# Own-channel product moved from ScalarE to GpSimd through an SBUF buffer, with the per-slot order of work on ScalarE, VectorE and TensorE rearranged and the projections issued earlier

A Trainium2 kernel in raw Bass, reviewed for correctness before it was run.

## The reference

~~~python
import numpy as np
import jax
import jax.numpy as jnp
def _softmax(x, axis=-1):
    return jax.nn.softmax(x, axis=axis)
def _gelu(x):
    return jax.nn.gelu(x, approximate=True)
def _silu(x):
    return jax.nn.silu(x)
def _sigmoid(x):
    return jax.nn.sigmoid(x)
def _layernorm(x, axis=-1, eps=1e-5):
    m = jnp.mean(x, axis=axis, keepdims=True)
    v = jnp.var(x, axis=axis, keepdims=True)
    return (x - m) / jnp.sqrt(v + eps)
def _scatter_add(tgt, idx, src, axis=0):
    return tgt.at[idx].add(src)
def _segment_sum(src, seg, n):
    return jax.ops.segment_sum(src, seg, n)
kernel_name = 'mk_conv_seq_d1_conv_nchw256_f40d03'
def setup_inputs(seed: int = 0):
    np.random.seed(seed)
    _w = jnp.asarray
    def _rec_inputs():
        import jax
        import jax.numpy as jnp
        _gk = jax.random.key(seed)
        x = 7.22e-05 + 1 * jax.random.normal(jax.random.fold_in(_gk, 1), (16, 256, 64, 32), jnp.float32)
        return x
    x = _rec_inputs()
    def _L0_conv_setup():
        import jax, jax.numpy as jnp
        import numpy as np
        B, C, H, W = (16, 256, 64, 32)
        HID = C // 8
        NEG = -9000000000000000.0
        def _spatial_adj(h, w):
            ii, jj = np.meshgrid(np.arange(h), np.arange(w), indexing='ij')
            pi, pj = (ii.reshape(-1), jj.reshape(-1))
            di = np.abs(pi[:, None] - pi[None, :])
            dj = np.abs(pj[:, None] - pj[None, :])
            return (di <= 1) & (dj <= 1) & ~((di == 0) & (dj == 0))
        def _channel_adj(c):
            i = np.arange(c)
            return np.abs(i[:, None] - i[None, :]) == 1
        def _bn_relu(y, g, b, m, v):
            inv = g / jnp.sqrt(v + 1e-05)
            return jax.nn.relu(y * inv[:, None, None] + (b - m * inv)[:, None, None])
        key = jax.random.key(seed)
        ks = jax.random.split(key, 12)
        return {'x': jax.random.normal(ks[0], (B, C, H, W), dtype=jnp.float32), 'wa': jax.random.normal(ks[1], (HID, C), dtype=jnp.float32) * 0.05, 'ga': jax.random.uniform(ks[2], (HID,), dtype=jnp.float32) + 0.5, 'ba': jax.random.normal(ks[3], (HID,), dtype=jnp.float32) * 0.1, 'ma': jnp.zeros((HID,), dtype=jnp.float32), 'va': jnp.ones((HID,), dtype=jnp.float32), 'ws': jax.random.normal(ks[4], (HID, C), dtype=jnp.float32) * 0.05, 'gs': jax.random.uniform(ks[5], (HID,), dtype=jnp.float32) + 0.5, 'bs': jax.random.normal(ks[6], (HID,), dtype=jnp.float32) * 0.1, 'ms': jnp.zeros((HID,), dtype=jnp.float32), 'vs': jnp.ones((HID,), dtype=jnp.float32), 'gama': jax.random.uniform(ks[7], (1,), dtype=jnp.float32)}
    _L0_conv_all = _L0_conv_setup()
    _L0_conv_in = {k: v for k, v in _L0_conv_all.items() if k in ('wa', 'ga', 'ba', 'ma', 'va', 'ws', 'gs', 'bs', 'ms', 'vs', 'gama', )}
    del _L0_conv_all
    return {
        "x": x,
        "L0_conv_wa": _L0_conv_in["wa"],
        "L0_conv_ga": _L0_conv_in["ga"],
        "L0_conv_ba": _L0_conv_in["ba"],
        "L0_conv_ma": _L0_conv_in["ma"],
        "L0_conv_va": _L0_conv_in["va"],
        "L0_conv_ws": _L0_conv_in["ws"],
        "L0_conv_gs": _L0_conv_in["gs"],
        "L0_conv_bs": _L0_conv_in["bs"],
        "L0_conv_ms": _L0_conv_in["ms"],
        "L0_conv_vs": _L0_conv_in["vs"],
        "L0_conv_gama": _L0_conv_in["gama"],
    }
def reference(x, L0_conv_wa, L0_conv_ga, L0_conv_ba, L0_conv_ma, L0_conv_va, L0_conv_ws, L0_conv_gs, L0_conv_bs, L0_conv_ms, L0_conv_vs, L0_conv_gama):
    import jax
    import jax.numpy as jnp
    def _L0_conv_ref(x, wa, ga, ba, ma, va, ws, gs, bs, ms, vs, gama):
        import jax, jax.numpy as jnp
        import numpy as np
        B, C, H, W = (16, 256, 64, 32)
        HID = C // 8
        NEG = -9000000000000000.0
        def _spatial_adj(h, w):
            ii, jj = np.meshgrid(np.arange(h), np.arange(w), indexing='ij')
            pi, pj = (ii.reshape(-1), jj.reshape(-1))
            di = np.abs(pi[:, None] - pi[None, :])
            dj = np.abs(pj[:, None] - pj[None, :])
            return (di <= 1) & (dj <= 1) & ~((di == 0) & (dj == 0))
        def _channel_adj(c):
            i = np.arange(c)
            return np.abs(i[:, None] - i[None, :]) == 1
        def _bn_relu(y, g, b, m, v):
            inv = g / jnp.sqrt(v + 1e-05)
            return jax.nn.relu(y * inv[:, None, None] + (b - m * inv)[:, None, None])
        b, c, h, w = x.shape
        n = h * w
        adj = jnp.asarray(_spatial_adj(h, w))
        cadj = jnp.asarray(_channel_adj(c))
        alpha = _bn_relu(jnp.einsum('bchw,oc->bohw', x, wa), ga, ba, ma, va)
        sigma = _bn_relu(jnp.einsum('bchw,oc->bohw', x, ws), gs, bs, ms, vs)
        xf = x.reshape(b, c, n)
        af = alpha.reshape(b, -1, n)
        sf = sigma.reshape(b, -1, n)
        att = jnp.einsum('bkn,bkm->bnm', af, sf)
        att = jax.nn.softmax(jnp.where(adj, att, NEG), axis=2)
        h_s = jnp.einsum('bnm,bcm->bcn', att, xf).reshape(b, c, h, w)
        Gc = jnp.einsum('bcn,bdn->bcd', xf, xf)
        catt = jax.nn.softmax(jnp.where(cadj, Gc, NEG), axis=2)
        h_p = jnp.einsum('bcd,bdn->bcn', catt, xf).reshape(b, c, h, w)
        h_prime = jax.nn.elu(h_s + h_p)
        return (1.0 - gama) * x + gama * h_prime
    def _gn(v, G=32, eps=1e-5):
        B_, C_, H_, W_ = v.shape
        g = v.reshape(B_, G, C_ // G, H_, W_)
        m = jnp.mean(g, axis=(2, 3, 4), keepdims=True)
        s = jnp.var(g, axis=(2, 3, 4), keepdims=True)
        return ((g - m) / jnp.sqrt(s + eps)).reshape(v.shape)
    def _ln_c(v, eps=1e-6):
        m = jnp.mean(v, axis=1, keepdims=True)
        s = jnp.var(v, axis=1, keepdims=True)
        return (v - m) / jnp.sqrt(s + eps)
    def _ln_t(v, eps=1e-5):
        m = jnp.mean(v, axis=-1, keepdims=True)
        s = jnp.var(v, axis=-1, keepdims=True)
        return (v - m) / jnp.sqrt(s + eps)
    def _to_tokens(v):
        B_, C_, H_, W_ = v.shape
        return v.reshape(B_, C_, H_ * W_).transpose(0, 2, 1)
    def _from_tokens(t, like):
        B_, C_, H_, W_ = like.shape
        return t.transpose(0, 2, 1).reshape(B_, C_, H_, W_)
    x = _L0_conv_ref(x, L0_conv_wa, L0_conv_ga, L0_conv_ba, L0_conv_ma, L0_conv_va, L0_conv_ws, L0_conv_gs, L0_conv_bs, L0_conv_ms, L0_conv_vs, L0_conv_gama)
    return x
_drawn_inputs = setup_inputs
def setup_inputs(seed=0):
    import zlib
    import numpy as np
    out = dict(_drawn_inputs(seed))
    spreads = {'L0_conv_ma': (0.0, 0.1),
     'L0_conv_va': (1.0, 0.6),
     'L0_conv_ms': (0.0, 0.3),
     'L0_conv_vs': (1.0, 0.594)}
    factors = {}
    for name, (base, spread) in spreads.items():
        noise = np.random.default_rng([zlib.crc32(name.encode()), seed]).standard_normal(out[name].shape)
        drawn = base * np.exp(spread * noise) if base else spread * noise
        out[name] = jnp.asarray(drawn.astype(out[name].dtype))
    for name, factor in factors.items():
        out[name] = (out[name] * factor).astype(out[name].dtype)
    return out
~~~

## The kernel before

This version passed the check below.

~~~python
from contextlib import ExitStack
import concourse.bass as bass
from concourse import mybir
B, C, H, W = 16, 256, 64, 32
HID = C // 8
P = 128
HALF = C // P
N = H * W
QUARTERS = P // HID
QR = H // QUARTERS
QN = QR * W
WIN = 4 * W
KEYS = WIN // 2
GROUPS = N // WIN
GQ = GROUPS // QUARTERS
STEPS = B * QUARTERS
XBUFS = 3
BLENDS = 4
NEG = -9000000000000000.0
BAND = HID + 1
SHIFT = 64
EDGE, HALO = 128, 384
SPREAD = 112
NEARS = 4 * 16
C_ID, C_DOWN = 0, P
C_BAND = 2 * P
C_END = C_BAND + 3 * BAND
C_MASK = C_END + 4
MASKS = 6 * WIN
C_ALL = C_MASK + MASKS
V_GAMA, V_ONE, V_MINUS = 8, 9, 10
def graph_attention(nc, x, w_t, vectors, constants, out):
    fp32, bf16 = mybir.dt.float32, mybir.dt.bfloat16
    ALU = mybir.AluOpType
    ACT = mybir.ActivationFunctionType
    AX = mybir.AxisListType
    x_img = x.rearrange("b (p h) r w -> b p h (r w)", h=HALF)
    out_img = out.rearrange("b (p h) r w -> b p h (r w)", h=HALF)
    ctx = ExitStack()
    with ctx:
        def sb(name, shape, dt=fp32):
            return ctx.enter_context(nc.sbuf_tensor(name, shape, dt))
        def bank(name):
            return ctx.enter_context(nc.psum_tensor(name, [P, 512], fp32))
        def sem(name):
            return ctx.enter_context(nc.semaphore(name))
        xs = [sb(f"x{j}", [P, HALF, N + 2 * W]) for j in range(XBUFS)]
        near = [sb(f"near{j}", [P, HALF, N]) for j in range(2)]
        upper = [sb(f"upper{j}", [P, GROUPS + 1, C]) for j in range(2)]
        const = sb("const", [P, C_ALL])
        ident_b = sb("ident_b", [P, P], bf16)
        mask_b = sb("mask_b", [P, MASKS], bf16)
        wt = sb("wt", [P, HALF, 2 * HID])
        vec = sb("vec", [P, 11])
        bn = sb("bn", [P, 8, 2])
        mix = sb("mix", [P, 2])
        query = [sb(f"query{j}", [P, QN]) for j in range(2)]
        key = [sb(f"key{j}", [P, QN + 2 * W]) for j in range(2)]
        neg_max = [sb(f"neg_max{i}", [P, GQ]) for i in range(2)]
        row_sum = [sb(f"row_sum{i}", [P, GQ]) for i in range(2)]
        row_inv = [sb(f"row_inv{i}", [P, GQ]) for i in range(2)]
        probs = [sb(f"probs{i}", [P, GQ, WIN]) for i in range(2)]
        probs_t = [sb(f"probs_t{i}", [P, GQ * P]) for i in range(2)]
        band = sb("band", [P, 3, BAND])
        gram = sb("gram", [P, 3])
        gram_e = sb("gram_e", [P, 2, 2])
        pair_max = sb("pair_max", [P, 2])
        gram_d = sb("gram_d", [P, 2, 2])
        gram_x = sb("gram_x", [P, 2, 2])
        pair_sum = sb("pair_sum", [P, 2])
        pair_inv = sb("pair_inv", [P, 2])
        catt = sb("catt", [P, 2, 2])
        elu = [sb(f"elu{i}", [P, HALF, QN]) for i in range(2)]
        blend = [sb(f"blend{i}", [P, HALF, QN]) for i in range(BLENDS)]
        xp = bank("xp")
        score = bank("score")
        et = bank("et")
        gb = bank("gb")
        z = [[bank(f"z{i}{h}") for h in range(HALF)] for i in range(2)]
        const_in = sem("const_in")
        ident_in = sem("ident_in")
        x_in = [[sem(f"x_in{j}{q}") for q in range(QUARTERS)] for j in range(XBUFS)]
        near_in = [[sem(f"near_in{j}{q}") for q in range(QUARTERS)] for j in range(2)]
        stored = [sem(f"stored{i}") for i in range(BLENDS)]
        pads_done = sem("pads_done")
        near_zero = sem("near_zero")
        casts_done = sem("casts_done")
        bn_step = sem("bn_step")
        bn_var = sem("bn_var")
        bn_root = sem("bn_root")
        bn_done = sem("bn_done")
        z_open = sem("z_open")
        xt_done = sem("xt_done")
        xt_out = sem("xt_out")
        query_done = sem("query_done")
        query_out = sem("query_out")
        key_done = sem("key_done")
        key_out = sem("key_out")
        halo_done = sem("halo_done")
        halo_out = sem("halo_out")
        score_done = sem("score_done")
        max_done = sem("max_done")
        exp_done = sem("exp_done")
        inv_done = sem("inv_done")
        norm_done = sem("norm_done")
        pt_done = sem("pt_done")
        pt_out = sem("pt_out")
        gram_done = sem("gram_done")
        gram_step = sem("gram_step")
        gram_side = sem("gram_side")
        shift_done = sem("shift_done")
        gram_ready = sem("gram_ready")
        gram_exp = sem("gram_exp")
        catt_done = sem("catt_done")
        product_done = sem("product_done")
        mix_done = sem("mix_done")
        z_half = sem("z_half")
        z_done = sem("z_done")
        ez_done = sem("ez_done")
        elu_done = sem("elu_done")
        gama_done = sem("gama_done")
        keep_done = sem("keep_done")
        blend_done = sem("blend_done")
        block = ctx.enter_context(nc.Block())
        ident = const[:, C_ID:C_ID + P]
        slots = range(-QUARTERS, STEPS + 3)
        def real(s):
            return 0 <= s < STEPS
        def cols(q):
            return slice(W + q * QN, W + (q + 1) * QN)
        @block.sync
        def _(sp):
            def load_x(b, q):
                if b >= XBUFS:
                    s = (b - XBUFS) * QUARTERS + q
                    sp.wait_ge(halo_done, b - XBUFS + 1)
                    sp.wait_ge(product_done, 2 * s + 2)
                    sp.wait_ge(keep_done, s + 1)
                    sp.wait_ge(near_in[(b - XBUFS) % 2][q], NEARS * ((b - XBUFS) // 2 + 1))
                sp.dma_start(xs[b % XBUFS][:, :, cols(q)], x_img[b][:, :, q * QN:(q + 1) * QN])\
                    .then_inc(x_in[b % XBUFS][q], 16)
            def build_near(b, q):
                sp.wait_ge(x_in[b % XBUFS][q], 16 * (b // XBUFS + 1))
                if b >= 2:
                    sp.wait_ge(mix_done, 2 * ((b - 2) * QUARTERS + q) + 2)
                j, signal = b % 2, near_in[b % 2][q]
                xb = xs[b % XBUFS]
                for lo, hi in ((0, SPREAD), (SPREAD, P - 1)):
                    sp.dma_start(near[j][lo + 1:hi + 1, 0, q * QN:(q + 1) * QN], xb[lo:hi, 1, cols(q)]).then_inc(signal, 16)
                    sp.dma_start(near[j][lo:hi, 1, q * QN:(q + 1) * QN], xb[lo + 1:hi + 1, 0, cols(q)]).then_inc(signal, 16)
            def store(s):
                sp.wait_ge(blend_done, s + 1)
                q = s % QUARTERS
                sp.dma_start(out_img[s // QUARTERS, :, :, q * QN:(q + 1) * QN], blend[s % BLENDS][:, :, :])\
                    .then_inc(stored[s % BLENDS], 16)
            sp.dma_start(const[:, 0:C_BAND], constants[:, 0:C_BAND]).then_inc(ident_in, 16)
            load_x(0, 0)
            sp.dma_start(vec[:, :], vectors).then_inc(const_in, 16)
            sp.dma_start(wt[:, :, :], w_t).then_inc(const_in, 16)
            for q in range(1, QUARTERS):
                load_x(0, q)
            sp.dma_start(const[:, C_BAND:], constants[:, C_BAND:]).then_inc(const_in, 16)
            sp.wait_ge(near_zero, 2)
            for t in slots:
                b, q = t // QUARTERS, t % QUARTERS
                if b + 2 < B:
                    load_x(b + 2, q)
                if b + 1 < B:
                    build_near(b + 1, q)
                if real(t - 3):
                    store(t - 3)
            for i in range(BLENDS):
                sp.wait_ge(stored[i], 16 * (STEPS // BLENDS))
        @block.gpsimd
        def _(pool):
            def keep_x(s):
                b, q = s // QUARTERS, s % QUARTERS
                if s == 0:
                    pool.wait_ge(bn_var, 1)
                pool.wait_ge(x_in[b % XBUFS][q], 16 * (b // XBUFS + 1))
                if s >= BLENDS:
                    pool.wait_ge(stored[s % BLENDS], 16 * (s // BLENDS))
                nc.gpsimd.tensor_scalar(blend[s % BLENDS][:, :, :], xs[b % XBUFS][:, :, cols(q)], mix[:, 0:1], mix[:, 1:2],
                                        ALU.mult, ALU.add).then_inc(keep_done, 1)
            def add_elu(s):
                pool.wait_ge(keep_done, s + 1)
                pool.wait_ge(gama_done, s + 1)
                nc.gpsimd.tensor_tensor(blend[s % BLENDS][:, :, :], elu[s % 2][:, :, :], blend[s % BLENDS][:, :, :],
                                        ALU.add).then_inc(blend_done, 1)
            for j in range(XBUFS):
                nc.gpsimd.memset(xs[j][:, :, 0:W], 0.0).then_inc(pads_done, 1)
                nc.gpsimd.memset(xs[j][:, :, W + N:], 0.0).then_inc(pads_done, 1)
            for j in range(2):
                nc.gpsimd.memset(near[j][:, :, :], 0.0).then_inc(near_zero, 1)
            for t in slots:
                if real(t - 1):
                    keep_x(t - 1)
                if real(t - 3):
                    add_elu(t - 3)
        @block.scalar
        def _(act):
            def move_xt(b, q, i):
                g = GQ * q + 2 * i
                act.wait_ge(xt_done, 2 * QUARTERS * b + 2 * q + i + 1)
                if b >= 2:
                    act.wait_ge(z_done, (b - 2) * QUARTERS + q + 1)
                nc.scalar.activation(upper[b % 2][:, g:g + 2, :], xp[:, :].rearrange("p (v c) -> p v c", v=2),
                                     ACT.Copy).then_inc(xt_out, 1)
            def move_query(b):
                act.wait_ge(query_done, b + 1)
                nc.scalar.activation(query[b % 2][:, :], gb[:, :], ACT.Relu, bias=bn[:, 7, 0:1], scale=bn[:, 6, 0:1])\
                    .then_inc(query_out, 1)
            def move_key(b):
                act.wait_ge(key_done, b + 1)
                nc.scalar.activation(key[b % 2][:, W:W + QN], gb[:, :], ACT.Relu, bias=bn[:, 7, 1:2],
                                     scale=bn[:, 6, 1:2]).then_inc(key_out, 1)
            def move_halo(b):
                act.wait_ge(halo_done, b + 1)
                nc.scalar.activation(key[b % 2][:, :].rearrange("p (r w) -> p r w", w=W)[:, 0:QR + 2:QR + 1, :],
                                     gb[:, HALO:HALO + 2 * W].rearrange("p (r w) -> p r w", w=W), ACT.Relu,
                                     bias=bn[:, 7, 1:2], scale=bn[:, 6, 1:2]).then_inc(halo_out, 1)
                if b >= 2:
                    act.wait_ge(z_done, (b - 1) * QUARTERS)
                nc.scalar.activation(upper[b % 2][0:KEYS, GROUPS, :], gb[0:KEYS, EDGE:EDGE + C], ACT.Copy)\
                    .then_inc(halo_out, 1)
            def exp_scores(s):
                act.wait_ge(max_done, s + 1)
                if s >= 2:
                    act.wait_ge(pt_done, s - 1)
                for v in range(GQ):
                    last = nc.scalar.activation(probs[s % 2][:, v, :], score[:, v * WIN:(v + 1) * WIN], ACT.Exp,
                                                bias=neg_max[s % 2][:, v:v + 1], accum_out=row_sum[s % 2][:, v:v + 1])
                last.then_inc(exp_done, 1)
            def exp_gram(b):
                act.wait_ge(gram_ready, b + 1)
                nc.scalar.activation(gram_x[:, :, :], gram_d[:, :, :], ACT.Exp).then_inc(gram_exp, 1)
            def weigh_own(s, h):
                b, q = s // QUARTERS, s % QUARTERS
                act.wait_ge(catt_done, b + 1)
                if s < 2:
                    act.wait_ge(z_open, 1)
                if s >= 2:
                    act.wait_ge(elu_done, 2 * (s - 2) + h + 1)
                nc.scalar.activation(z[s % 2][h][:, :], xs[b % XBUFS][:, 1 - h, cols(q)], ACT.Identity,
                                     scale=catt[:, h, 1 - h:2 - h], bias=vec[:, V_ONE:V_ONE + 1]).then_inc(product_done, 1)
            def exp_z(s, h):
                act.wait_ge(z_done, s + 1)
                if s >= 2:
                    act.wait_ge(blend_done, s - 1)
                nc.scalar.activation(elu[s % 2][:, h, :], z[s % 2][h][:, :], ACT.Exp, bias=vec[:, V_MINUS:V_MINUS + 1])\
                    .then_inc(ez_done, 1)
            def times_gama(s):
                act.wait_ge(elu_done, 2 * s + 2)
                nc.scalar.activation(elu[s % 2][:, :, :], elu[s % 2][:, :, :], ACT.Identity,
                                     scale=vec[:, V_GAMA:V_GAMA + 1]).then_inc(gama_done, 1)
            act.wait_ge(bn_var, 1)
            nc.scalar.activation(bn[:, 1, :], bn[:, 0, :], ACT.Sqrt).then_inc(bn_root, 1)
            act.wait_ge(bn_done, 1)
            for t in slots:
                b, q = t // QUARTERS, t % QUARTERS
                if b + 1 < B:
                    move_xt(b + 1, q, 0)
                for h in range(HALF):
                    if real(t - 3):
                        exp_z(t - 3, h)
                if real(t):
                    exp_scores(t)
                if b + 1 < B:
                    move_xt(b + 1, q, 1)
                if q == 1 and 0 <= b < B:
                    exp_gram(b)
                if q == 2 and b + 1 < B:
                    move_query(b + 1)
                if q == 3 and b + 1 < B:
                    move_key(b + 1)
                for h in range(HALF):
                    if real(t - 1):
                        weigh_own(t - 1, h)
                if real(t - 3):
                    times_gama(t - 3)
                if q == 3 and b + 1 < B:
                    move_halo(b + 1)
        @block.vector
        def _(dve):
            steps = [0]
            def chain(ins):
                steps[0] += 1
                ins.then_inc(bn_step, 1)
                dve.wait_ge(bn_step, steps[0])
            gram_steps = [0]
            def then(ins):
                gram_steps[0] += 1
                ins.then_inc(gram_step, 1)
                dve.wait_ge(gram_step, gram_steps[0])
            def maxima(s):
                dve.wait_ge(score_done, s + 1)
                nc.vector.reduce_max(neg_max[s % 2][:, :], score[:, :].rearrange("p (v m) -> p v m", m=WIN), AX.X,
                                     negate=True).then_inc(max_done, 1)
            def normalise(s):
                dve.wait_ge(exp_done, s + 1)
                nc.vector.reciprocal(row_inv[s % 2][:, :], row_sum[s % 2][:, :]).then_inc(inv_done, 1)
                dve.wait_ge(inv_done, s + 1)
                nc.vector.tensor_tensor(probs[s % 2][:, :, :], probs[s % 2][:, :, :],
                                        row_inv[s % 2][:, :].unsqueeze(2).to_broadcast([P, GQ, WIN]),
                                        ALU.mult).then_inc(norm_done, 1)
            def move_probs(s):
                dve.wait_ge(pt_done, s + 1)
                if s >= 2:
                    dve.wait_ge(z_done, s - 1)
                nc.vector.tensor_copy(probs_t[s % 2][:, :], et[:, :]).then_inc(pt_out, 1)
            def mix_channels(s, h):
                b, q = s // QUARTERS, s % QUARTERS
                dve.wait_ge(near_in[b % 2][q], NEARS * (b // 2 + 1))
                dve.wait_ge(product_done, 2 * s + h + 1)
                zh = z[s % 2][h]
                nc.vector.scalar_tensor_tensor(zh[:, :], near[b % 2][:, h, q * QN:(q + 1) * QN], catt[:, h, h:h + 1],
                                               zh[:, :], ALU.mult, ALU.add).then_inc(mix_done, 1)
            def elu_out(s, h):
                dve.wait_ge(ez_done, 2 * s + h + 1)
                nc.vector.scalar_tensor_tensor(elu[s % 2][:, h, :], elu[s % 2][:, h, :], 1.0, z[s % 2][h][:, :],
                                               ALU.min, ALU.max).then_inc(elu_done, 1)
            def gram_pick(b):
                dve.wait_ge(gram_done, b + 1)
                then(nc.vector.tensor_tensor(band[:, :, :], const[:, C_BAND:C_BAND + 3 * BAND]
                                             .rearrange("p (l k) -> p l k", l=3),
                                             gb[:, 0:BAND].unsqueeze(1).to_broadcast([P, 3, BAND]),
                                             ALU.mult))
                nc.vector.reduce_sum(gram[:, :], band[:, :, :], AX.X).then_inc(gram_side, 1)
            def gram_softmax_in(b):
                dve.wait_ge(gram_side, b + 1)
                flat = gram_e[:, :, :].rearrange("p s l -> p (s l)")
                nc.vector.tensor_tensor(flat[:, 0:3], gram[:, :], const[:, C_END:C_END + 3], ALU.add)
                dve.wait_ge(shift_done, b + 1)
                then(nc.vector.tensor_tensor(flat[:, 3:4], gb[:, SHIFT:SHIFT + 1], const[:, C_END + 3:C_END + 4],
                                             ALU.add))
                then(nc.vector.reduce_max(pair_max[:, :], gram_e[:, :, :], AX.X))
                nc.vector.tensor_tensor(gram_d[:, :, :], gram_e[:, :, :],
                                        pair_max[:, :].unsqueeze(2).to_broadcast([P, 2, 2]),
                                        ALU.subtract).then_inc(gram_ready, 1)
            def gram_softmax_out(b):
                dve.wait_ge(gram_exp, b + 1)
                then(nc.vector.reduce_sum(pair_sum[:, :], gram_x[:, :, :], AX.X))
                then(nc.vector.reciprocal(pair_inv[:, :], pair_sum[:, :]))
                nc.vector.tensor_tensor(catt[:, :, :], gram_x[:, :, :],
                                        pair_inv[:, :].unsqueeze(2).to_broadcast([P, 2, 2]),
                                        ALU.mult).then_inc(catt_done, 1)
            dve.wait_ge(ident_in, 16)
            nc.vector.tensor_copy(ident_b[:, :], ident).then_inc(casts_done, 1)
            dve.wait_ge(const_in, 48)
            nc.vector.tensor_copy(mask_b[:, :], const[:, C_MASK:C_MASK + MASKS]).then_inc(casts_done, 1)
            part = vec[:, 0:8].rearrange("p (s n) -> p n s", s=2)
            chain(nc.vector.tensor_scalar(bn[:, 0, :], part[:, 3, :], 1e-5, None, ALU.add))
            nc.vector.tensor_scalar(mix[:, 0:1], vec[:, 8:9], -1.0, 1.0, ALU.mult, ALU.add)
            nc.vector.tensor_scalar(mix[:, 1:2], vec[:, 8:9], -1.0, None, ALU.mult).then_inc(bn_var, 1)
            dve.wait_ge(bn_root, 1)
            chain(nc.vector.reciprocal(bn[:, 2, :], bn[:, 1, :]))
            chain(nc.vector.tensor_tensor(bn[:, 3, :], bn[:, 0, :], bn[:, 2, :], ALU.mult))
            chain(nc.vector.tensor_tensor(bn[:, 4, :], bn[:, 1, :], bn[:, 3, :], ALU.add))
            chain(nc.vector.tensor_scalar(bn[:, 3, :], bn[:, 4, :], 0.5, None, ALU.mult))
            chain(nc.vector.reciprocal(bn[:, 5, :], bn[:, 3, :]))
            chain(nc.vector.tensor_tensor(bn[:, 6, :], part[:, 0, :], bn[:, 5, :], ALU.mult))
            chain(nc.vector.tensor_tensor(bn[:, 2, :], part[:, 2, :], bn[:, 6, :], ALU.mult))
            nc.vector.tensor_tensor(bn[:, 7, :], part[:, 1, :], bn[:, 2, :], ALU.subtract).then_inc(bn_done, 1)
            for t in slots:
                b, q = t // QUARTERS, t % QUARTERS
                if q == 1 and 0 <= b < B:
                    gram_softmax_in(b)
                if real(t):
                    maxima(t)
                for h in range(HALF):
                    if real(t - 3):
                        elu_out(t - 3, h)
                if q == 1 and 0 <= b < B:
                    gram_softmax_out(b)
                if real(t):
                    normalise(t)
                if q == 0 and 0 <= b < B:
                    gram_pick(b)
                if real(t - 1):
                    move_probs(t - 1)
                for h in range(HALF):
                    if real(t - 1):
                        mix_channels(t - 1, h)
        @block.tensor
        def _(pe):
            def mm(o, l, r, start, stop, **kw):
                return nc.tensor.matmul(o, l, r, start=start, stop=stop, skip_group_check=True, **kw)
            def transpose_x(b, q, i):
                xb = xs[b % XBUFS]
                pe.wait_ge(x_in[b % XBUFS][q], 16 * (b // XBUFS + 1))
                if b + q + i > 0:
                    pe.wait_ge(xt_out, 2 * QUARTERS * b + 2 * q + i)
                for v in range(2):
                    at0 = (GQ * q + 2 * i + v) * WIN
                    for h in range(HALF):
                        last = nc.tensor.transpose(xp[:, v * C + h * P:v * C + (h + 1) * P], xb[:, h, at0:at0 + WIN], ident)
                last.then_inc(xt_done, 1)
            def project(b, weights, signal):
                xb = xs[b % XBUFS]
                for h in range(HALF):
                    for q in range(QUARTERS):
                        last = mm(gb[q * HID:(q + 1) * HID, :], wt[:, h, weights], xb[:, h, cols(q)],
                                  h == 0, h == HALF - 1, tile_position=(0, q * HID))
                last.then_inc(signal, 1)
            def project_query(b):
                pe.wait_ge(x_in[b % XBUFS][QUARTERS - 1], 16 * (b // XBUFS + 1))
                if b > 0:
                    pe.wait_ge(gram_ready, b)
                project(b, slice(0, HID), query_done)
            def project_key(b):
                pe.wait_ge(query_out, b + 1)
                project(b, slice(HID, 2 * HID), key_done)
            def edges(b):
                xb = xs[b % XBUFS]
                pe.wait_ge(key_out, b + 1)
                for h in range(HALF):
                    nc.tensor.transpose(gb[0:KEYS, EDGE + h * P:EDGE + (h + 1) * P],
                                        xb[:, h, GROUPS * WIN:GROUPS * WIN + KEYS], ident)
                for h in range(HALF):
                    rows = xb[:, h, :].rearrange("p (r w) -> p r w", w=W)
                    for q in range(QUARTERS):
                        last = mm(gb[q * HID:(q + 1) * HID, HALO:HALO + 2 * W], wt[:, h, HID:],
                                  rows[:, q * QR:q * QR + QR + 2:QR + 1, :],
                                  h == 0, h == HALF - 1, tile_position=(0, q * HID))
                last.then_inc(halo_done, 1)
            def gram_band(b):
                pe.wait_ge(xt_out, 2 * QUARTERS * (b + 1))
                pe.wait_ge(halo_out, 2 * (b + 1))
                for g in range(GROUPS + 1):
                    k = P if g < GROUPS else KEYS
                    for blk in range(P // HID):
                        mine, other = blk * HID, P + blk * HID - 1
                        last = mm(gb[mine:mine + HID, 0:BAND], upper[b % 2][0:k, g, mine:mine + HID],
                                  upper[b % 2][0:k, g, other:other + BAND], g == 0, g == GROUPS, tile_position=(0, mine))
                last.then_inc(gram_done, 1)
            def shift_gram(b):
                pe.wait_ge(gram_side, b + 1)
                mm(gb[:, SHIFT:SHIFT + 1], const[:, C_DOWN:C_DOWN + P], gram[:, 0:1], True, True)\
                    .then_inc(shift_done, 1)
            def scores(s):
                b, q = s // QUARTERS, s % QUARTERS
                pe.wait_ge(halo_out, 2 * (b + 1))
                if s > 0:
                    pe.wait_ge(exp_done, s)
                m0 = (q > 0) * WIN + (q == QUARTERS - 1) * WIN
                mm(score[:, :], ident_b[:, :], mask_b[:, m0:m0 + GQ * WIN], True, False)
                rows = slice(q * HID, (q + 1) * HID)
                for v in range(GQ):
                    k0 = v * WIN
                    own = query[b % 2][rows, k0:k0 + KEYS]
                    low = query[b % 2][rows, k0 + KEYS:k0 + WIN]
                    mm(score[0:64, k0:k0 + WIN], own, key[b % 2][rows, k0:k0 + WIN],
                       False, True, tile_position=(q * HID, 0))
                    mm(score[64:P, k0:k0 + KEYS], low, key[b % 2][rows, k0 + WIN:k0 + WIN + KEYS],
                       False, True, tile_position=(q * HID, 64))
                    last = mm(score[64:P, k0 + KEYS:k0 + WIN], low, key[b % 2][rows, k0 + KEYS:k0 + WIN],
                              False, True, tile_position=(q * HID, 64))
                last.then_inc(score_done, 1)
            def transpose_probs(s):
                pe.wait_ge(norm_done, s + 1)
                if s > 0:
                    pe.wait_ge(pt_out, s)
                for v in range(GQ):
                    last = nc.tensor.transpose(et[:, v * P:(v + 1) * P], probs[s % 2][:, v, :], ident)
                last.then_inc(pt_done, 1)
            def z_sums(s, phase):
                b, q = s // QUARTERS, s % QUARTERS
                if phase == 0:
                    pe.wait_ge(pt_out, s + 1)
                    pe.wait_ge(mix_done, 2 * s + 2)
                else:
                    pe.wait_ge(z_half, s + 1)
                up, pt = upper[b % 2], probs_t[s % 2]
                def add(row, h, g, lo, hi):
                    return mm(z[s % 2][h][:, lo:hi], up[row:row + KEYS, GQ * q + g, h * P:(h + 1) * P],
                              pt[row:row + KEYS, lo:hi], False, True, tile_position=(row, 0))
                even, odd = phase, 1 - phase
                add(0, even, 0, 0, KEYS)
                for g in range(GQ):
                    add(64, odd, g, g * WIN, (g + 1) * WIN)
                    last = add(0, even, g + 1, g * WIN + KEYS, min((g + 1) * WIN + KEYS, QN))
                last.then_inc(z_done if phase else z_half, 1)
            pe.wait_ge(ident_in, 16)
            pe.wait_ge(pads_done, 2 * XBUFS)
            for t in slots:
                b, q = t // QUARTERS, t % QUARTERS
                if b + 1 < B:
                    transpose_x(b + 1, q, 0)
                if t == 0:
                    pe.wait_ge(casts_done, 2)
                    for i in range(2):
                        for h in range(HALF):
                            last = mm(z[i][h][:, :], ident_b[:, :], mask_b[:, 0:QN], True, True)
                    last.then_inc(z_open, 1)
                if q == 0 and real(t - 2):
                    z_sums(t - 2, 0)
                if real(t):
                    scores(t)
                if q == 0 and 0 <= b < B:
                    gram_band(b)
                if q > 0 and real(t - 2):
                    z_sums(t - 2, 0)
                if b + 1 < B:
                    transpose_x(b + 1, q, 1)
                if real(t - 1):
                    transpose_probs(t - 1)
                if q == 2 and b + 1 < B:
                    if b < 0:
                        pe.wait_ge(const_in, 48)
                    project_query(b + 1)
                if q == 3 and b + 1 < B:
                    project_key(b + 1)
                if real(t - 2):
                    z_sums(t - 2, 1)
                if q == 0 and 0 <= b < B:
                    shift_gram(b)
                if q == 3 and b + 1 < B:
                    edges(b + 1)
def shape_constants():
    import numpy as np
    const = np.zeros((P, C_ALL), np.float32)
    i = np.arange(P)
    const[i, C_ID + i] = 1.0
    const[i[1:], C_DOWN + i[:-1]] = 1.0
    const[i, C_BAND + i % HID] = 1.0
    const[0, C_BAND] = 0.0
    for n in range(1, 3):
        const[i, C_BAND + n * BAND + i % HID + 1] = 1.0
    const[0, C_END] = NEG
    const[P - 1, C_END + 3] = NEG
    kind, query_row, query_col = i // KEYS, (i // W) % 2 + 1, i % W
    key_row, key_col = np.arange(WIN) // W, np.arange(WIN) % W
    key_row = (key_row + 2 * kind[:, None]) % 4
    di = abs(query_row[:, None] - key_row)
    dj = abs(query_col[:, None] - key_col)
    near = (di <= 1) & (dj <= 1) & ~((di == 0) & (dj == 0))
    for n in range(6):
        inside = np.ones((P, WIN), bool)
        if n == 0:
            inside &= ~((kind[:, None] == 0) & (key_row == 0))
        if n == 5:
            inside &= ~((kind[:, None] == 1) & (key_row == 3))
        const[:, C_MASK + n * WIN:C_MASK + (n + 1) * WIN] = np.where(near & inside, 0.0, NEG)
    return const
def kernel(**inputs):
    import numpy as np
    import concourse.bacc as bacc
    from concourse.bass_utils import run_bass_kernel_spmd
    a = {name.replace("L0_conv_", ""): np.asarray(v) for name, v in inputs.items()}
    w_t = np.concatenate([a["wa"], a["ws"]], axis=0).T.reshape(P, HALF, 2 * HID)
    norms = np.stack([a[n + s] for s in "as" for n in "gbmv"], axis=1)
    vectors = np.concatenate([np.tile(norms, (QUARTERS, 1)), np.tile(a["gama"].reshape(1, 1), (P, 1)),
                              np.tile(np.array([[1.0, -1.0]], np.float32), (P, 1))], axis=1)
    arrays = {"x_dram": a["x"], "w_dram": w_t, "vectors_dram": vectors, "constants_dram": shape_constants()}
    arrays = {name: np.ascontiguousarray(v) for name, v in arrays.items()}
    nc = bacc.Bacc("TRN2", target_bir_lowering=False, num_devices=1)
    args = [nc.dram_tensor(name, v.shape, mybir.dt.from_np(v.dtype), kind="ExternalInput").ap()
            for name, v in arrays.items()]
    out = nc.dram_tensor("out_dram", (B, C, H, W), mybir.dt.float32, kind="ExternalOutput").ap()
    graph_attention(nc, *args, out)
    result = run_bass_kernel_spmd(nc, [arrays], core_ids=[0])
    return result.results[0]["out_dram"]
~~~

## The change

The change takes the own-channel weighting off ScalarE. GpSimd now computes `x * catt + 1` into a double-buffered `product` tile, and VectorE adds the neighbour term and writes the sum into the z bank. Work inside each slot is reordered so that results other engines wait for come out sooner. The query projection, key projection and edge work are issued earlier on TensorE. The two constant columns of `vec` are dropped in favour of immediates.

~~~diff
--- before.py
+++ after.py
@@ -27,9 +27,9 @@
 C_END = C_BAND + 3 * BAND
 C_MASK = C_END + 4
 MASKS = 6 * WIN
 C_ALL = C_MASK + MASKS
-V_GAMA, V_ONE, V_MINUS = 8, 9, 10
+V_GAMA = 8
 def graph_attention(nc, x, w_t, vectors, constants, out):
     fp32, bf16 = mybir.dt.float32, mybir.dt.bfloat16
     ALU = mybir.AluOpType
     ACT = mybir.ActivationFunctionType
@@ -50,9 +50,9 @@
         const = sb("const", [P, C_ALL])
         ident_b = sb("ident_b", [P, P], bf16)
         mask_b = sb("mask_b", [P, MASKS], bf16)
         wt = sb("wt", [P, HALF, 2 * HID])
-        vec = sb("vec", [P, 11])
+        vec = sb("vec", [P, 9])
         bn = sb("bn", [P, 8, 2])
         mix = sb("mix", [P, 2])
         query = [sb(f"query{j}", [P, QN]) for j in range(2)]
         key = [sb(f"key{j}", [P, QN + 2 * W]) for j in range(2)]
@@ -69,8 +69,9 @@
         gram_x = sb("gram_x", [P, 2, 2])
         pair_sum = sb("pair_sum", [P, 2])
         pair_inv = sb("pair_inv", [P, 2])
         catt = sb("catt", [P, 2, 2])
+        product = [sb(f"product{i}", [P, HALF, QN]) for i in range(2)]
         elu = [sb(f"elu{i}", [P, HALF, QN]) for i in range(2)]
         blend = [sb(f"blend{i}", [P, HALF, QN]) for i in range(BLENDS)]
         xp = bank("xp")
         score = bank("score")
@@ -181,8 +182,16 @@
                 if s >= BLENDS:
                     pool.wait_ge(stored[s % BLENDS], 16 * (s // BLENDS))
                 nc.gpsimd.tensor_scalar(blend[s % BLENDS][:, :, :], xs[b % XBUFS][:, :, cols(q)], mix[:, 0:1], mix[:, 1:2],
                                         ALU.mult, ALU.add).then_inc(keep_done, 1)
+            def weigh_own(s):
+                b, q = s // QUARTERS, s % QUARTERS
+                pool.wait_ge(catt_done, b + 1)
+                if s >= 2:
+                    pool.wait_ge(mix_done, 2 * (s - 2) + 2)
+                for h in range(HALF):
+                    nc.gpsimd.tensor_scalar(product[s % 2][:, h, :], xs[b % XBUFS][:, 1 - h, cols(q)],
+                                            catt[:, h, 1 - h:2 - h], 1.0, ALU.mult, ALU.add).then_inc(product_done, 1)
             def add_elu(s):
                 pool.wait_ge(keep_done, s + 1)
                 pool.wait_ge(gama_done, s + 1)
                 nc.gpsimd.tensor_tensor(blend[s % BLENDS][:, :, :], elu[s % 2][:, :, :], blend[s % BLENDS][:, :, :],
@@ -194,8 +203,9 @@
                 nc.gpsimd.memset(near[j][:, :, :], 0.0).then_inc(near_zero, 1)
             for t in slots:
                 if real(t - 1):
                     keep_x(t - 1)
+                    weigh_own(t - 1)
                 if real(t - 3):
                     add_elu(t - 3)
         @block.scalar
         def _(act):
@@ -233,22 +243,13 @@
                 last.then_inc(exp_done, 1)
             def exp_gram(b):
                 act.wait_ge(gram_ready, b + 1)
                 nc.scalar.activation(gram_x[:, :, :], gram_d[:, :, :], ACT.Exp).then_inc(gram_exp, 1)
-            def weigh_own(s, h):
-                b, q = s // QUARTERS, s % QUARTERS
-                act.wait_ge(catt_done, b + 1)
-                if s < 2:
-                    act.wait_ge(z_open, 1)
-                if s >= 2:
-                    act.wait_ge(elu_done, 2 * (s - 2) + h + 1)
-                nc.scalar.activation(z[s % 2][h][:, :], xs[b % XBUFS][:, 1 - h, cols(q)], ACT.Identity,
-                                     scale=catt[:, h, 1 - h:2 - h], bias=vec[:, V_ONE:V_ONE + 1]).then_inc(product_done, 1)
             def exp_z(s, h):
                 act.wait_ge(z_done, s + 1)
                 if s >= 2:
                     act.wait_ge(blend_done, s - 1)
-                nc.scalar.activation(elu[s % 2][:, h, :], z[s % 2][h][:, :], ACT.Exp, bias=vec[:, V_MINUS:V_MINUS + 1])\
+                nc.scalar.activation(elu[s % 2][:, h, :], z[s % 2][h][:, :], ACT.Exp, bias=-1.0)\
                     .then_inc(ez_done, 1)
             def times_gama(s):
                 act.wait_ge(elu_done, 2 * s + 2)
                 nc.scalar.activation(elu[s % 2][:, :, :], elu[s % 2][:, :, :], ACT.Identity,
@@ -257,28 +258,25 @@
             nc.scalar.activation(bn[:, 1, :], bn[:, 0, :], ACT.Sqrt).then_inc(bn_root, 1)
             act.wait_ge(bn_done, 1)
             for t in slots:
                 b, q = t // QUARTERS, t % QUARTERS
+                for h in range(HALF):
+                    if real(t - 3):
+                        exp_z(t - 3, h)
                 if b + 1 < B:
                     move_xt(b + 1, q, 0)
-                for h in range(HALF):
-                    if real(t - 3):
-                        exp_z(t - 3, h)
+                if q == 2 and b + 1 < B:
+                    move_query(b + 1)
+                if q == 3 and b + 1 < B:
+                    move_key(b + 1)
+                if real(t - 3):
+                    times_gama(t - 3)
+                if q == 1 and 0 <= b < B:
+                    exp_gram(b)
                 if real(t):
                     exp_scores(t)
                 if b + 1 < B:
                     move_xt(b + 1, q, 1)
-                if q == 1 and 0 <= b < B:
-                    exp_gram(b)
-                if q == 2 and b + 1 < B:
-                    move_query(b + 1)
-                if q == 3 and b + 1 < B:
-                    move_key(b + 1)
-                for h in range(HALF):
-                    if real(t - 1):
-                        weigh_own(t - 1, h)
-                if real(t - 3):
-                    times_gama(t - 3)
                 if q == 3 and b + 1 < B:
                     move_halo(b + 1)
         @block.vector
         def _(dve):
@@ -311,11 +309,15 @@
             def mix_channels(s, h):
                 b, q = s // QUARTERS, s % QUARTERS
                 dve.wait_ge(near_in[b % 2][q], NEARS * (b // 2 + 1))
                 dve.wait_ge(product_done, 2 * s + h + 1)
-                zh = z[s % 2][h]
-                nc.vector.scalar_tensor_tensor(zh[:, :], near[b % 2][:, h, q * QN:(q + 1) * QN], catt[:, h, h:h + 1],
-                                               zh[:, :], ALU.mult, ALU.add).then_inc(mix_done, 1)
+                if s < 2:
+                    dve.wait_ge(z_open, 1)
+                else:
+                    dve.wait_ge(elu_done, 2 * (s - 2) + h + 1)
+                nc.vector.scalar_tensor_tensor(z[s % 2][h][:, :], near[b % 2][:, h, q * QN:(q + 1) * QN],
+                                               catt[:, h, h:h + 1], product[s % 2][:, h, :],
+                                               ALU.mult, ALU.add).then_inc(mix_done, 1)
             def elu_out(s, h):
                 dve.wait_ge(ez_done, 2 * s + h + 1)
                 nc.vector.scalar_tensor_tensor(elu[s % 2][:, h, :], elu[s % 2][:, h, :], 1.0, z[s % 2][h][:, :],
                                                ALU.min, ALU.max).then_inc(elu_done, 1)
@@ -362,23 +364,23 @@
             chain(nc.vector.tensor_tensor(bn[:, 2, :], part[:, 2, :], bn[:, 6, :], ALU.mult))
             nc.vector.tensor_tensor(bn[:, 7, :], part[:, 1, :], bn[:, 2, :], ALU.subtract).then_inc(bn_done, 1)
             for t in slots:
                 b, q = t // QUARTERS, t % QUARTERS
+                for h in range(HALF):
+                    if real(t - 3):
+                        elu_out(t - 3, h)
                 if q == 1 and 0 <= b < B:
                     gram_softmax_in(b)
                 if real(t):
                     maxima(t)
-                for h in range(HALF):
-                    if real(t - 3):
-                        elu_out(t - 3, h)
+                if real(t - 1):
+                    move_probs(t - 1)
                 if q == 1 and 0 <= b < B:
                     gram_softmax_out(b)
+                if q == 0 and 0 <= b < B:
+                    gram_pick(b)
                 if real(t):
                     normalise(t)
-                if q == 0 and 0 <= b < B:
-                    gram_pick(b)
-                if real(t - 1):
-                    move_probs(t - 1)
                 for h in range(HALF):
                     if real(t - 1):
                         mix_channels(t - 1, h)
         @block.tensor
@@ -503,20 +505,20 @@
                 if b + 1 < B:
                     transpose_x(b + 1, q, 1)
                 if real(t - 1):
                     transpose_probs(t - 1)
-                if q == 2 and b + 1 < B:
+                if q == 1 and b + 1 < B:
                     if b < 0:
                         pe.wait_ge(const_in, 48)
                     project_query(b + 1)
+                if q == 2 and b + 1 < B:
+                    project_key(b + 1)
                 if q == 3 and b + 1 < B:
-                    project_key(b + 1)
+                    edges(b + 1)
                 if real(t - 2):
                     z_sums(t - 2, 1)
                 if q == 0 and 0 <= b < B:
                     shift_gram(b)
-                if q == 3 and b + 1 < B:
-                    edges(b + 1)
 def shape_constants():
     import numpy as np
     const = np.zeros((P, C_ALL), np.float32)
     i = np.arange(P)
@@ -548,10 +550,9 @@
     from concourse.bass_utils import run_bass_kernel_spmd
     a = {name.replace("L0_conv_", ""): np.asarray(v) for name, v in inputs.items()}
     w_t = np.concatenate([a["wa"], a["ws"]], axis=0).T.reshape(P, HALF, 2 * HID)
     norms = np.stack([a[n + s] for s in "as" for n in "gbmv"], axis=1)
-    vectors = np.concatenate([np.tile(norms, (QUARTERS, 1)), np.tile(a["gama"].reshape(1, 1), (P, 1)),
-                              np.tile(np.array([[1.0, -1.0]], np.float32), (P, 1))], axis=1)
+    vectors = np.concatenate([np.tile(norms, (QUARTERS, 1)), np.tile(a["gama"].reshape(1, 1), (P, 1))], axis=1)
     arrays = {"x_dram": a["x"], "w_dram": w_t, "vectors_dram": vectors, "constants_dram": shape_constants()}
     arrays = {name: np.ascontiguousarray(v) for name, v in arrays.items()}
     nc = bacc.Bacc("TRN2", target_bir_lowering=False, num_devices=1)
     args = [nc.dram_tensor(name, v.shape, mybir.dt.from_np(v.dtype), kind="ExternalInput").ap()
~~~

## The check

The check is the build for the chip, then a run in the instruction-level simulator with its race detector on. The run must end, and the outputs must be finite and agree with the reference within bounds. The ways it can end:

A. it passes
B. a data race: two accesses to the same memory (SBUF, PSUM or DRAM) that nothing orders, a PSUM bank conflict among them
C. a semaphore race: a wait that different increments can meet, or an increment or clear that is not ordered with a wait and can change what the wait sees
D. deadlock or hang: instructions wait on each other for ever, whether the build finds the cycle, the simulator stops, or the run times out
E. NaN or inf turns up in an output or on the way
F. wrong values: finite, but they differ from the reference by more than the check allows
G. a read of memory that was never written or still holds another tile's data, or an access out of bounds
H. the build refuses the kernel: no space, an operand or instruction that the hardware rules do not allow, or a check of the builder such as low-precision accumulation
I. the chip stops the program with an error

## The review, before the run

**xs, read by the projections (least trusted).** `x_in[j][q]` is one semaphore per quarter. `project` reads `xb[:, h, cols(q)]` for all four quarters, but `project_query` waits only on `x_in[b % XBUFS][QUARTERS - 1]`. Quarters 0 to 2 depend on TensorE having already passed the `x_in` waits in `transpose_x`.

- Before, the call stood at `q == 2`, after `transpose_x(b + 1, 0..2, ·)`.
- Now it stands under `if q == 1 and b + 1 < B:`. By then TensorE has waited on quarters 0 and 1 through the transposes, and on 3 explicitly. It has not waited on quarter 2.

First instance: at t = -3, TensorE has passed `ident_in`, `pads_done`, `xt_out`, `const_in >= 48`, `x_in[0][0]`, `x_in[0][1]` and `x_in[0][3]`. It then reads `xs[0][:, :, 1056:1568]`, which `load_x(0, 2)` writes.

An indirect order was looked for. The only waiters on `x_in[·][2]` are `transpose_x` (slot 4b+2), `build_near(b+1, 2)` on SP, and `keep_x` one batch later. None of them signals TensorE before slot 4b+1. `gram_ready` comes from DVE, which has seen nothing of that load. The three `const_in` DMAs carry their own semaphore.

Both loads leave on SP's queue, but the Trainium skill's DMA page says completion is not FIFO per issuing engine, so quarter 3 landing does not prove quarter 2. The surrounding code follows the same view: `load_x` waits on `near_in` even though those DMAs also come from SP. The gap recurs in every batch. Values would probably be right in a run, since quarter 2 is issued earlier, but nothing orders the write and the read. A detector that takes queue order as completion order would miss it.

**product.** Pool writes it and DVE reads it after `product_done, 2*s+h+1`. Reuse waits for `mix_done, 2*(s-2)+2`. Safe.

**xs in weigh_own.** `keep_x(t-1)` just before it on Pool waits for the same `x_in`. `load_x` still waits for `product_done, 2*s+2`. Safe.

**catt.** Pool waits for `catt_done`. DVE's own read follows `product_done`, so the write is complete. The rewrite for the next batch follows `mix_channels(4b+3)`, which has seen both products. Safe.

**z banks.** DVE writes after `z_open` (s < 2) or `elu_done, 2*(s-2)+h+1`. That covers exp_z through `ez_done` and z_sums through `z_done`. TensorE waits for both mixes. The z_open matmuls set the written bits, and a VectorE write leaves them alone, so `start=False` still accumulates. Safe.

**gb.** project_query(b+1) waits for `gram_ready >= b+1`, which follows DVE's SHIFT read. project_key waits for `query_out`, edges for `key_out`, and gram_band for `halo_out`. Safe.

**Deadlock, slot by slot.**
- `move_probs(t-1)` before `normalise(t)` needs `transpose_probs(t-1)`, which needs `norm_done = t` from the previous slot.
- `times_gama(t-3)` before `exp_scores(t)` needs `elu_out(t-3)`, now first on DVE.
- `exp_gram(b)` needs gram_softmax_in, which precedes maxima.
- `edges` needs move_key, which precedes exp_scores.
- `shift_gram` needs gram_pick, which follows a move_probs whose transpose TensorE has already issued.
- `weigh_own(4b)` needs catt from DVE slot 4b+1, before that slot's mix.

No cycle found.

**Semaphores.** `product_done` gets two increments per step, all from Pool. `mix_done` and `elu_done` come only from DVE. Counts match the waits.

**Space and operands.** `product` adds 8 KiB, for about 171 KiB per partition against roughly 208 usable. Pool touches only SBUF. In mix_channels both tensor inputs are in SBUF and the output is fp32 PSUM.

**Immediate bias.** `bias=-1.0` on Exp replaces a pointer column. The Trainium skill's ScalarE page allows immediate bias; a builder restriction is a smaller worry.

**Numerics.** z still carries the +1. exp(z-1), min 1, max z gives ELU+1, and `mix[:, 1:2]` removes gama. Unchanged.

A 0.21, B 0.58, C 0.02, D 0.03, E 0.01, F 0.03, G 0.02, H 0.09, I 0.01

Forecast: B

## The result

The version passed the check. It also gave the right result on a Trainium2 chip.

## An earlier try

An earlier version of this change failed with a data race:

~~~text
RaceCondition: Single-core race (core 0)
WRITE(z10) without proper synchronization with prior op READ(z10) which is DVE instruction #661, but this WRITE is only synchronized with DVE instructions through #660.
Prior Instruction I-4415 : DVE TensorScalarPtr wait:S[ez_done]>=123 out=[dt.float32@elu1_set:[[1024, 128], [1, 512]]] in=[dt.float32@elu1_set:[[1024, 128], [1, 512]], 1, dt.float32@z10_set:[[512, 128], [1, 512]]] op0=AluOpType.min reverse0=False op1=AluOpType.max reverse1=False apply_transpose=False is_tensor_scalar_addr=False is_scalar_tensor_tensor=True is_tensor_tensor_scan=False negate_second_output=False  update:S[elu_done]++1
Current Instruction I-4423 : DVE TensorScalarPtr wait:S[product_done]>=127 out=[dt.float32@z10_set:[[512, 128], [1, 512]]] in=[dt.float32@near1_set+1536:[[4096, 128], [1, 512]], dt.float32@catt_set:[[4, 128], [1, 1]], dt.float32@product1_set:[[1024, 128], [1, 512]]] op0=AluOpType.mult reverse0=False op1=AluOpType.add reverse1=False apply_transpose=False is_tensor_scalar_addr=False is_scalar_tensor_tensor=True is_tensor_tensor_scan=False negate_second_output=False  update:S[mix_done]++1
~~~

From that version to this one:

~~~diff
--- before.py
+++ after.py
@@ -312,6 +312,8 @@
                 dve.wait_ge(product_done, 2 * s + h + 1)
                 if s < 2:
                     dve.wait_ge(z_open, 1)
+                else:
+                    dve.wait_ge(elu_done, 2 * (s - 2) + h + 1)
                 nc.vector.scalar_tensor_tensor(z[s % 2][h][:, :], near[b % 2][:, h, q * QN:(q + 1) * QN],
                                                catt[:, h, h:h + 1], product[s % 2][:, h, :],
                                                ALU.mult, ALU.add).then_inc(mix_done, 1)
~~~

## Why

**z banks: the place an earlier try got wrong.** `mix_channels(s, h)` now opens `z[s % 2][h]` with a VectorE write. The last reader of that bank is `elu_out(s - 2, h)`, also on VectorE and earlier in the same slot. In the earlier try nothing in `mix_channels` waited for that read, and the race detector refused it.

The report can be counted out. `wait:S[ez_done]>=123` gives 2s+h+1 = 123, so the reader is `elu_out(61, 0)`. `wait:S[product_done]>=127` gives `mix_channels(63, 0)`. Both run in slot 64 and use `z10`.

Slot 64 is special because `real(64)` is false. In full slots, `normalise(t)` waits for `exp_done`. ScalarE reaches `exp_scores(t)` only after `times_gama(t - 3)` has waited for `elu_done`, so the read was ordered indirectly. Slot 64 has no `exp_scores` and no `normalise`, so that chain is gone. This fits the report naming the last step, but no run isolates the indirect chain.

The added `dve.wait_ge(elu_done, 2 * (s - 2) + h + 1)` asks for 123 at s = 63, h = 0. That is the count `elu_out(61, 0)` itself produces. It cannot hang, because the producer comes first in VectorE's own order. For s < 2 the wait is `z_open`.

**Accumulation onto z.** The `z_open` matmuls set the written bits, VectorE writes leave them alone, and `z_sums` adds with start false. `z_sums` waits for `mix_done, 2 * s + 2`, so both halves are written first.

**product.** VectorE waits for `product_done, 2 * s + h + 1`. GpSimd reuses a buffer only after `mix_done, 2 * (s - 2) + 2`. Waiting for `+ 1` there would by itself have allowed the reuse while half 1 could still be unread (not run). `load_x` still waits for `product_done, 2 * s + 2`, so `xs` is not overwritten under GpSimd.

**catt.** GpSimd reads it after `catt_done, b + 1`. Before the next batch's write, VectorE passes `move_probs(4b+4)` in slot 4b+5. Its `pt_done` follows TensorE's `z_sums(4b+3, 0)`, which waited for both mixes of step 4b+3.

**xs under the earlier projection.** `project_query` at `q == 1` reads quarter 2 but waits explicitly only for quarter 3; the transposes have covered 0 and 1. What supports this is the DMA page of the Trainium skill. A completion increment is a strongly ordered write that lands after every earlier write of the same SDMA engine.

Both quarters come from `load_x`, on SP's queue, in order, with 128 partitions slowest on both sides. Each therefore uses all 16 engines. Quarter 3's count of 16 holds one increment from each engine, behind that engine's share of quarter 2. Quarter 3 on fewer engines than quarter 2, or issued before it, would break this (not run). How the detector ordered the two loads is not shown.

**gb and the cycle question.** `project_query(b+1)` waits for `gram_ready`, `project_key` for `query_out`, and `edges` for `key_out`. ScalarE now runs `move_query` and `move_key` before `exp_scores`, and their projections were issued one slot earlier on TensorE. Each of these waits is met by work of the same slot or an earlier one, and the run ended.

**Numerics and operands.** The sum is still x·catt + 1 + near·catt in fp32. `bias=-1.0` was accepted and gave right values.

## On a chip

The version also gave the right result on a Trainium2 chip. One right run does not prove that quarter 2 has always landed when `project_query` reads it; that rests on the skill's account of strongly ordered semaphore writes and on both loads using all 16 engines.

## The review in hindsight

The forecast of B was wrong. The step that went wrong is "so quarter 3 landing does not prove quarter 2". It took the sentence that completion is not FIFO per issuing engine as covering every pair of DMAs. The page's example is a later DMA on one engine against an earlier one on 16, and its mechanism is a semaphore write ordered behind all earlier writes of the same engine.

The code shows that the pair here is different. Both loads are the same `sp.dma_start(xs[b % XBUFS][:, :, cols(q)], ...)` with 128 partitions slowest, so both use 16 engines, and quarter 2 is issued first. Counting the engines would have answered the suspicion for the chip; what the detector takes as ordered is not shown.

The supporting remark about `near_in` does not carry over: that wait keeps a load from overwriting `xs` while other DMAs still read it.

The rest held. The review was right that no explicit wait for quarter 2 precedes the read, and that values would probably be right. It also named `elu_done, 2*(s-2)+h+1` as what protects the z banks, which is the very wait the earlier try lacked.

## What to carry to other kernels

When work moves from one engine to another, list the waits the old place held and check that each is carried over, even where reader and writer now share an engine: the earlier try shows that program order on VectorE was not accepted. Check the drain slots at the end of a pipeline separately, since an order that comes indirectly through other work is lost where that work is no longer issued. Before calling two DMAs of one queue unordered, work out which SDMA engines each uses and in which order they are issued, because each engine's increment lands behind that engine's earlier writes. A wait on the semaphore of the DMA whose data is read needs no such count.
